# A change to a kernel

A Trainium2 kernel in raw Bass. Each change is traced through the code before it is run; then its result is given, and at the end why.

## The inputs

The reference program's inputs, by name, type and shape:

~~~text
x: float32 [4, 1024, 1024]
ctx_1024: float32 [4, 1024, 512]
L0_attn_Wa: float32 [64, 1024]
L0_attn_ba: float32 [64]
L0_attn_Wb: float32 [64, 1024]
L0_attn_bb: float32 [64]
L0_attn_Wout: float32 [1024, 64]
L0_attn_bout: float32 [1024]
L0_xattn_Wq: float32 [128, 512]
L0_xattn_bq: float32 [128]
L0_xattn_Wk: float32 [128, 512]
L0_xattn_bk: float32 [128]
L0_ffn_factors: float32 [8, 1024, 1024]
L0_ffn_bias: float32 [1024]
~~~

## The kernel

This version passes the check below.

~~~python
from contextlib import ExitStack
import concourse.bass as bass
from concourse import mybir
ALU = mybir.AluOpType
ACT = mybir.ActivationFunctionType
AX = mybir.AxisListType
F32 = mybir.dt.float32
F16 = mybir.dt.float16
I32 = mybir.dt.int32
P = 128
HALF = 512
EPS = 1e-5
XN_SCALE = 2.0 ** 10
PROB_SCALE = 2.0 ** 15
HS_SCALE = 2.0 ** 4
W_TOP = 2.0 ** 14
LEAD = dict(turn_ctx=19, project=18, q_tile=11, energy=10, scale_probs=9, probs=8, ln1=2, mixer=1, attend=0, ffn=-1)
EARLY = dict(ln1=7, norm1=6, turn1=5, gates=4, output=2, norm2=1, turn2=1)
LOADS = dict(ctx_load=21, x_load=3, store=-1, x_first=10, rows=6)
class Tile:
    def __init__(self, half, odd, first):
        self.half, self.odd, self.first = half, odd, first
    @property
    def n(self):
        return 2 * self.half + self.odd
class Slice:
    def __init__(self, half, odd, first):
        self.half, self.odd, self.first = half, odd, first
    def tile(self, lead, tiles, start=0):
        first = self.first + lead
        if not start <= first < tiles:
            return None
        odd = (self.odd + lead) % 2
        return Tile(self.half + (self.odd + lead - odd) // 2, odd, first)
    def step(self, name, tiles):
        if self.first == -EARLY[name]:
            return Tile(0, 0, 0)
        return self.tile(LEAD["ln1" if name in ("ln1", "norm1") else "mixer"], tiles, 1)
def walk(eng, leads, tiles, body, starts=None, counts=None, loops_from=None):
    starts, counts = starts or {}, counts or {}
    lo = min(starts.get(k, 0) - v for k, v in leads.items())
    hi = max(counts.get(k, tiles) - v for k, v in leads.items())
    def active(s):
        def state(k, v):
            t, t0 = s + v, starts.get(k, 0)
            return 0 if t < t0 or t >= counts.get(k, tiles) else (1 + t - t0 if t - t0 < 2 else 3)
        alone = s if s < 0 else None
        return (alone,) + tuple(state(k, v) for k, v in sorted(leads.items()))
    s = lo
    while s < hi:
        e = s
        while e < hi and active(e) == active(s):
            e += 1
        pairs = (e - s) // 2
        if pairs >= 2 and (loops_from is None or s >= loops_from):
            c, odd = s // 2, s % 2
            with eng.Fori(0, pairs) as i:
                body(Slice(i + c, odd, s))
                body(Slice(i + c + odd, 1 - odd, s + 1))
            s += 2 * pairs
        else:
            body(Slice(s // 2, s % 2, s))
            s += 1
def decoder_kernel(nc, x, ctx_in, wa, ba, wb, bb, wout, bout, wq, bq, wk, bk, factors, fbias, out):
    B, T, D = x.shape
    C = ctx_in.shape[2]
    S = wa.shape[0]
    R = factors.shape[0]
    TILES = B * T // P
    PER = T // P
    KD, KC = D // P, C // P
    assert 2 * S == P and wq.shape[0] == P and T == D == 2 * HALF and ctx_in.shape[1] == T and PER == 8
    CTX_FIRST = 8
    RSQRT_R = float(R) ** -0.5
    x_rows = x.rearrange("b (j p) d -> (b j) p d", p=P)
    ctx_rows = ctx_in.rearrange("b (j p) c -> (b j) p c", p=P)
    out_rows = out.rearrange("b (j p) d -> (b j) p d", p=P)
    f_rows = factors.rearrange("r (a k p) e -> r a p k e", k=2, p=P)
    F_PARTS = KD // 2
    with ExitStack() as stack:
        def sb(name, shape, dt=F32):
            return stack.enter_context(nc.sbuf_tensor(name, shape, dt))
        def sem(name):
            return stack.enter_context(nc.semaphore(name))
        def psum(name):
            return stack.enter_context(nc.psum_tensor(name, [P, 2 * HALF], F32))
        ps_attend, ps_ffn, ps_c, ps_t = psum("ps_attend"), psum("ps_ffn"), psum("ps_c"), psum("ps_t")
        pt_hi = sb("pt_hi", [P, 2, KD, T], F16)
        pt_lo = sb("pt_lo", [P, 2, KD, T], F16)
        f_store = sb("f_store", [P, KD + 2, D])
        x_in = sb("x_in", [P, 2, D])
        x_mid = sb("x_mid", [P, 2, D])
        x_out = sb("x_out", [P, 2, D])
        xn12, xn3 = sb("xn12", [P, D]), sb("xn3", [P, D])
        xn1T = sb("xn1T", [P, 2, D], F16)
        xn2T = sb("xn2T", [P, 2, D], F16)
        xn3T = sb("xn3T", [P, 2, 2, D], F16)
        ctx_nat = sb("ctx_nat", [P, 2, C])
        ctxT = sb("ctxT", [P, 2, C])
        qT = sb("qT", [P, 2, T])
        kT = sb("kT", [P, 2, T])
        q_tile = sb("q_tile", [P, 2, P])
        probs = sb("probs", [P, 2, T])
        wabT = sb("wabT", [P, 2, D], F16)
        woutT = sb("woutT", [P, 2, D], F16)
        wqT = sb("wqT", [P, C])
        wkT = sb("wkT", [P, C])
        wab_nat, wout_nat = x_mid[:, 0, :], x_mid[:, 1, :]
        wq_nat, wk_nat = x_out[:, 0, 0:C], x_out[:, 0, C:2 * C]
        ctx_first = [ap.rearrange("p a (b c) -> p (a b) c", c=C) for ap in (probs[:, :, :], x_in[:, :, :])]
        bout_all = sb("bout_all", [P, D])
        fbias_all = sb("fbias_all", [P, D])
        ident = sb("ident", [P, P])
        bq_col, bk_col = sb("bq_col", [P, 1]), sb("bk_col", [P, 1])
        bab_col = sb("bab_col", [P, 1])
        gate_a = sb("gate_a", [S, P])
        gate_b = sb("gate_b", [S, P])
        hs = gate_b
        hs_parts = sb("hs_parts", [P, P], F16)
        carry = sb("carry", [S, 1])
        keep = sb("keep", [S, TILES + 1])
        stats = sb("stats", [P, 3, 12])
        meanvar = sb("meanvar", [P, 3, 2])
        norm = sb("norm", [P, 3, 4])
        affine = sb("affine", [P, 2])
        f_most = sb("f_most", [P, F_PARTS])
        minus_half = sb("minus_half", [P, 1])
        neg_max = sb("neg_max", [P, 1])
        row_sum = sb("row_sum", [P, 1])
        row_inv = sb("row_inv", [P, 1])
        wab_s, wout_s, f_s = sb("wab_s", [P, 6]), sb("wout_s", [P, 6]), sb("f_s", [P, 6])
        wqk_loaded, wab_loaded, wout_loaded = sem("wqk_loaded"), sem("wab_loaded"), sem("wout_loaded")
        cols_loaded, rows_loaded = sem("cols_loaded"), sem("rows_loaded")
        f_loaded = [sem(f"f_loaded{a}") for a in range(F_PARTS)]
        x_loaded = [sem("x_loaded0"), sem("x_loaded1")]
        ctx_loaded = [sem("ctx_loaded0"), sem("ctx_loaded1")]
        ctx_first_loaded = [sem("ctx_first_loaded0"), sem("ctx_first_loaded1")]
        stored = [sem("stored0"), sem("stored1")]
        ident_ready, const_ready, gp_const_ready = sem("ident_ready"), sem("const_ready"), sem("gp_const_ready")
        w_psum, w_psum_read = sem("w_psum"), sem("w_psum_read")
        wab_step, wout_step, f_step = sem("wab_step"), sem("wout_step"), sem("f_step")
        w_rowmax, w_allmax, w_scaled, w_hi = (
            sem("w_rowmax"), sem("w_allmax"), sem("w_scaled"), sem("w_hi"))
        f_max, f_allmax, f_hi, f_lo = sem("f_max"), sem("f_allmax"), sem("f_hi"), sem("f_lo")
        wait_carrier = sem("wait_carrier")
        ctx_turned, ctxT_ready, qk_done, qk_ready = (
            sem("ctx_turned"), sem("ctxT_ready"), sem("qk_done"), sem("qk_ready"))
        q_tile_ready, energy_done, max_ready, exp_done, inv_ready, probs_ready = (
            sem("q_tile_ready"), sem("energy_done"), sem("max_ready"), sem("exp_done"), sem("inv_ready"),
            sem("probs_ready"))
        probs_turned, pt_hi_ready, pt_ready = sem("probs_turned"), sem("pt_hi_ready"), sem("pt_ready")
        ln_parts = [sem(f"ln{k}_parts") for k in range(3)]
        ln_stats = [sem(f"ln{k}_stats") for k in range(3)]
        ln_var = [sem(f"ln{k}_var") for k in range(3)]
        ln_rstd = [sem(f"ln{k}_rstd") for k in range(3)]
        ln_scales = [sem(f"ln{k}_scales") for k in range(3)]
        ln_done = [sem(f"ln{k}_done") for k in range(3)]
        xn_turned = [sem(f"xn{k}_turned") for k in range(3)]
        xn_hi = [sem(f"xn{k}_hi") for k in range(3)]
        xnT_ready = [sem(f"xn{k}T_ready") for k in range(3)]
        affine_done, res1_ready = sem("affine_done"), sem("res1_ready")
        ab_done, gates_ready, scan_done, hs_hi, hs_ready, carry_ready = (
            sem("ab_done"), sem("gates_ready"), sem("scan_done"), sem("hs_hi"), sem("hs_ready"), sem("carry_ready"))
        mixer_done, x1_ready = sem("mixer_done"), sem("x1_ready")
        attend_done, x2_ready, bias_added, ffn_done, out_ready = (
            sem("attend_done"), sem("x2_ready"), sem("bias_added"), sem("ffn_done"), sem("out_ready"))
        blocks8 = lambda ap: ap.rearrange("p (k m) -> p k m", m=P)
        wout_4d = wout_nat.rearrange("p (k a s) -> p k a s", k=KD, a=2)
        f_part = lambda k: f_store[:, k + 2, :].bitcast(F16)
        xns = (xn12, xn12, xn3)
        def parity(t):
            return (t.half // (PER // 2)) % 2
        def in_batch(t):
            return (t.half % (PER // 2)) * (2 * P) + t.odd * P
        def batch_tiles(t):
            return (t.half // (PER // 2)) * PER + PER
        def ps_probs(sl):
            return ps_c if sl.first > 1 else ps_ffn
        def ps_energy(t):
            return ps_attend if t.first < LEAD["energy"] and not t.odd else ps_c
        def ps_gates(t):
            return ps_t if t.first else ps_c
        def ps_xn1(t):
            return ps_t if t.first else ps_attend
        block = stack.enter_context(nc.Block())
        @block.sync
        def _(sp):
            sp.dma_start(wq_nat, wq).then_inc(wqk_loaded, 16)
            sp.dma_start(wk_nat, wk).then_inc(wqk_loaded, 16)
            for a in range(2):
                sp.dma_start(ctx_first[a], ctx_rows[4 * a:4 * a + 4].rearrange("j p c -> p j c"))\
                  .then_inc(ctx_first_loaded[a], 16)
            with nc.allow_non_contiguous_dma(reason="bias columns, 128 words each"):
                sp.dma_start(bq_col[:, :], bq.rearrange("(p a) -> p a", a=1)).then_inc(cols_loaded, 16)
                sp.dma_start(bk_col[:, :], bk.rearrange("(p a) -> p a", a=1)).then_inc(cols_loaded, 16)
                sp.dma_start(bab_col[0:S, :], ba.rearrange("(p a) -> p a", a=1)).then_inc(cols_loaded, 16)
                sp.dma_start(bab_col[S:P, :], bb.rearrange("(p a) -> p a", a=1)).then_inc(cols_loaded, 16)
            sp.dma_start(wab_nat[0:S, :], wa).then_inc(wab_loaded, 16)
            sp.dma_start(wab_nat[S:P, :], wb).then_inc(wab_loaded, 16)
            for copy in range(2):
                sp.dma_start(wout_4d[:, :, copy, :], wout.rearrange("(k p) s -> p k s", p=P)).then_inc(wout_loaded, 16)
            for t in range(2):
                sp.dma_start(ctx_nat[:, t, :], ctx_rows[CTX_FIRST + t]).then_inc(ctx_loaded[t], 16)
            def loads(sl):
                t = sl.tile(LOADS["ctx_load"], TILES, CTX_FIRST + 2)
                if t:
                    sp.wait_ge(ctx_turned, t.n - 1)
                    sp.dma_start(ctx_nat[:, t.odd, :], ctx_rows[t.n]).then_inc(ctx_loaded[t.odd], 16)
                if sl.tile(LOADS["x_first"], 1):
                    sp.wait_ge(ctx_turned, CTX_FIRST)
                    for n in range(2):
                        sp.dma_start(x_in[:, n, :], x_rows[n]).then_inc(x_loaded[n], 16)
                if sl.tile(LOADS["rows"], 1):
                    sp.dma_start(bout_all[:, :], bout.partition_broadcast(P)).then_inc(rows_loaded, 16)
                    sp.dma_start(fbias_all[:, :], fbias.partition_broadcast(P)).then_inc(rows_loaded, 16)
                t = sl.tile(LOADS["x_load"], TILES, 2)
                if t:
                    sp.wait_ge(x1_ready, t.n - 1)
                    sp.dma_start(x_in[:, t.odd, :], x_rows[t.n]).then_inc(x_loaded[t.odd], 16)
                t = sl.tile(LOADS["store"], TILES)
                if t:
                    sp.wait_ge(out_ready, t.n + 1)
                    sp.dma_start(out_rows[t.n], x_out[:, t.odd, :]).then_inc(stored[t.odd], 16)
            walk(sp, LOADS, TILES, loads, starts=dict(ctx_load=CTX_FIRST + 2, x_load=2), counts=dict(x_first=1, rows=1))
            for odd in range(2):
                sp.wait_ge(stored[odd], 16 * TILES // 2)
        @block.gpsimd
        def _(gp):
            gp.memset(ident[:, :], 0.0).then_inc(gp_const_ready, 1)
            gp.memset(minus_half[:, :], -0.5).then_inc(gp_const_ready, 1)
            gp.wait_ge(gp_const_ready, 2)
            gp.affine_select(out=ident[:, :], in_=ident[:, :], compare_op=ALU.not_equal, fill=1.0, base=0,
                             pattern=[[-1, P]], channel_multiplier=1).then_inc(ident_ready, 1)
            def carry_wait():
                gp.sem_inc(wait_carrier, 1)
            def scales(k, t):
                gp.wait_ge(ln_stats[k], t.n + 1)
                if t.first:
                    gp.wait_ge(ln_done[k], t.n)
                carry_wait()
                gp.tensor_scalar(norm[:, k, 0:1], meanvar[:, k, 1:2], EPS, XN_SCALE ** -2, ALU.add, ALU.mult)\
                  .then_inc(ln_var[k], 1)
                gp.wait_ge(ln_var[k], t.n + 1)
                gp.tensor_tensor(norm[:, k, 1:2], norm[:, k, 0:1], minus_half[:, :], ALU.pow).then_inc(ln_rstd[k], 1)
                gp.wait_ge(ln_rstd[k], t.n + 1)
                carry_wait()
                gp.tensor_scalar(norm[:, k, 2:3], meanvar[:, k, 0:1], norm[:, k, 1:2], -1.0, ALU.mult, ALU.mult)\
                  .then_inc(ln_scales[k], 1)
            chunks = [(r, a) for r in range(R) for a in range(F_PARTS)]
            def add_factors(n):
                for r, a in chunks[:n]:
                    part = f_store[:, 2 * a:2 * a + 2, :]
                    if r:
                        gp.wait_ge(f_loaded[a], 16 * r)
                        gp.dma_start(part, f_rows[r, a], accum_op=ALU.add).then_inc(f_loaded[a], 16)
                    else:
                        gp.dma_start(part, f_rows[r, a]).then_inc(f_loaded[a], 16)
                del chunks[:n]
            gp.wait_ge(wqk_loaded, 32)
            gp.wait_ge(ctx_first_loaded[0], 16)
            def body(sl):
                if sl.first < -11 or sl.first in (-5, -3):
                    add_factors(1)
                if sl.first == 0:
                    add_factors(3)
                if sl.first == -16:
                    gp.wait_ge(w_rowmax, 2)
                    gp.partition_all_reduce(wout_s[:, 1:2], wout_s[:, 0:1], P, bass.bass_isa.ReduceOp.max)\
                      .then_inc(w_allmax, 1)
                t = sl.step("turn1", TILES)
                if t:
                    gp.wait_ge(ln_done[0], t.n + 1)
                    carry_wait()
                    gp.tensor_scalar(affine[:, 0:1], norm[:, 0, 1:2], 1.0 / XN_SCALE, 1.0, ALU.mult, ALU.add)
                    gp.tensor_scalar(affine[:, 1:2], norm[:, 0, 2:3], 1.0 / XN_SCALE, 0.0, ALU.mult, ALU.add)\
                      .then_inc(affine_done, 1)
                    gp.wait_ge(affine_done, 2 * t.n + 1)
                    carry_wait()
                    gp.tensor_scalar(x_in[:, t.odd, :], x_in[:, t.odd, :], affine[:, 0:1], affine[:, 1:2],
                                     ALU.mult, ALU.add).then_inc(affine_done, 1)
                    if t.first == 0:
                        gp.wait_ge(rows_loaded, 32)
                    gp.wait_ge(affine_done, 2 * t.n + 2)
                    gp.tensor_tensor(x_in[:, t.odd, :], x_in[:, t.odd, :], bout_all[:, :], ALU.add)\
                      .then_inc(res1_ready, 1)
                t = sl.tile(LEAD["scale_probs"], TILES)
                if t:
                    gp.wait_ge(inv_ready, t.n + 1)
                    carry_wait()
                    gp.tensor_scalar(probs[:, t.odd, :], probs[:, t.odd, :], row_inv[:, :], PROB_SCALE, ALU.mult, ALU.mult)\
                      .then_inc(probs_ready, 1)
                if sl.first == 1:
                    gp.wait_ge(f_max, F_PARTS + 1)
                    gp.partition_all_reduce(f_s[:, 1:2], f_s[:, 0:1], P, bass.bass_isa.ReduceOp.max)\
                      .then_inc(f_allmax, 1)
                if -11 <= sl.first < 0:
                    add_factors(2 if sl.first in (-11, -9, -7, -2, -1) else 1)
                if sl.first == 0:
                    add_factors(2)
                t = sl.tile(LEAD["attend"], TILES)
                if t:
                    scales(2, t)
                t = sl.step("output", TILES)
                if t:
                    scales(1, t)
                t = sl.step("ln1", TILES)
                if t:
                    scales(0, t)
                if sl.first == 0:
                    add_factors(R * F_PARTS)
                t = sl.tile(LEAD["attend"], TILES)
                if t:
                    gp.wait_ge(x2_ready, t.n + 1)
                    if t.first >= 2:
                        gp.wait_ge(stored[t.odd], 16 * t.half)
                    gp.tensor_tensor(x_out[:, t.odd, :], x_mid[:, t.odd, :], fbias_all[:, :], ALU.add)\
                      .then_inc(bias_added, 1)
            walk(gp, LEAD, TILES, body, loops_from=0)
        @block.scalar
        def _(act):
            def high(out_ap, psum_ap, scale=1.0):
                return nc.scalar.activation(out_ap, psum_ap, ACT.Copy, scale=scale)
            act.wait_ge(w_psum, 1)
            nc.scalar.copy(wqT[:, :], ps_t[:, 0:C]).then_inc(w_psum_read, 1)
            nc.scalar.copy(wkT[:, :], ps_t[:, C:2 * C]).then_inc(w_psum_read, 1)
            def normalise(k, t, src):
                act.wait_ge(ln_scales[k], t.n + 1)
                if k == 1:
                    act.wait_ge(xn_turned[0], t.n + 1)
                elif t.first:
                    act.wait_ge(xn_turned[1 if k == 0 else 2], t.n)
                nc.scalar.activation(xns[k][:, :], src, ACT.Identity, bias=norm[:, k, 2:3], scale=norm[:, k, 1:2])\
                  .then_inc(ln_done[k], 1)
            def split_factors(ks):
                for k in ks:
                    if k < KD - 2:
                        act.wait_ge(f_lo, KD - 2 - k)
                    nc.scalar.activation(f_part(k)[:, 0:D], f_store[:, k, :], ACT.Copy, scale=f_s[:, 3:4])\
                      .then_inc(f_hi, 1)
            def body(sl):
                ta = sl.tile(LEAD["attend"], TILES)
                def high_probs():
                    t = sl.tile(LEAD["probs"], TILES)
                    if t:
                        act.wait_ge(probs_turned, t.n + 1)
                        if t.first > PER:
                            act.wait_ge(attend_done, t.n - PER)
                        high(pt_hi[:, parity(t), :, bass.ds(in_batch(t), P)], blocks8(ps_probs(sl)[:, :]))\
                            .then_inc(pt_hi_ready, 1)
                def exponentials():
                    t = sl.tile(LEAD["energy"], TILES)
                    if t:
                        act.wait_ge(max_ready, t.n + 1)
                        if t.first >= 2:
                            act.wait_ge(probs_turned, t.n - 1)
                        if t.first:
                            act.wait_ge(inv_ready, t.n)
                        nc.scalar.activation(probs[:, t.odd, :], ps_energy(t)[:, :], ACT.Exp, bias=neg_max[:, :],
                                             accum_out=row_sum[:, :]).then_inc(exp_done, 1)
                if sl.first == -LEAD["energy"]:
                    act.wait_ge(w_psum, 2)
                    high(wabT[:, 0, :], ps_ffn[:, :]).then_inc(w_hi, 1)
                    act.wait_ge(w_psum, 3)
                    high(woutT[:, 0, :], ps_attend[:, :]).then_inc(w_hi, 1)
                if sl.first == 2:
                    split_factors((KD - 3, KD - 4))
                t = sl.step("turn1", TILES)
                if t:
                    act.wait_ge(xn_turned[0], t.n + 1)
                    if t.first:
                        act.wait_ge(ab_done, t.n)
                    high(xn1T[:, 0, :], ps_xn1(t)[:, :]).then_inc(xn_hi[0], 1)
                if sl.first == 2:
                    split_factors(reversed(range(KD - 4)))
                t = sl.step("gates", TILES)
                if t:
                    act.wait_ge(ab_done, t.n + 1)
                    if t.first == 0:
                        act.wait_ge(cols_loaded, 64)
                    if t.first:
                        act.wait_ge(hs_ready, t.n)
                        act.wait_ge(carry_ready, t.n)
                    nc.scalar.activation(gate_a[:, :], ps_gates(t)[0:S, 0:P], ACT.Tanh, bias=bab_col[0:S, :],
                                         scale=wab_s[0:S, 4:5])
                    nc.scalar.activation(gate_b[:, :], ps_gates(t)[S:P, 0:P], ACT.Tanh, bias=bab_col[S:P, :],
                                         scale=wab_s[S:P, 4:5]).then_inc(gates_ready, 1)
                t = sl.tile(LEAD["turn_ctx"], TILES)
                if t:
                    act.wait_ge(ctx_turned, t.n + 1)
                    if t.first >= 2:
                        act.wait_ge(qk_done, t.n - 1)
                    nc.scalar.copy(ctxT[:, t.odd, :], ps_t[:, HALF:HALF + C]).then_inc(ctxT_ready, 1)
                if ta:
                    normalise(2, ta, x_mid[:, ta.odd, :])
                t = sl.tile(LEAD["project"], TILES)
                if t:
                    act.wait_ge(qk_done, t.n + 1)
                    if t.first == 0:
                        act.wait_ge(cols_loaded, 64)
                    if t.first > PER:
                        act.wait_ge(energy_done, t.n - PER)
                    for dst, at, bias in ((qT, 0, bq_col), (kT, P, bk_col)):
                        nc.scalar.activation(dst[:, parity(t), bass.ds(in_batch(t), P)], ps_t[:, at:at + P],
                                             ACT.Identity, bias=bias[:, :]).then_inc(qk_ready, 1)
                if ta:
                    act.wait_ge(xn_turned[2], ta.n + 1)
                    if ta.first >= 2:
                        act.wait_ge(ffn_done, ta.n - 1)
                    high(xn3T[:, ta.odd, 0, :], ps_t[:, :]).then_inc(xn_hi[2], 1)
                t = sl.step("norm2", TILES)
                if t:
                    normalise(1, t, x_mid[:, t.odd, :])
                if sl.first < -1:
                    exponentials()
                high_probs()
                t = sl.step("turn2", TILES)
                if t:
                    act.wait_ge(xn_turned[1], t.n + 1)
                    if t.first:
                        act.wait_ge(attend_done, t.n)
                    high(xn2T[:, 0, :], ps_t[:, :]).then_inc(xn_hi[1], 1)
                t = sl.step("norm1", TILES)
                if t:
                    normalise(0, t, x_in[:, t.odd, :])
                if sl.first >= -1:
                    exponentials()
                if sl.first == 1:
                    act.wait_ge(f_step, 4)
                    split_factors((KD - 1, KD - 2))
            walk(act, LEAD, TILES, body)
        @block.vector
        def _(dve):
            V = nc.vector
            V.memset(keep[:, :], 1.0).then_inc(const_ready, 1)
            dve.wait_ge(const_ready, 1)
            V.memset(keep[:, 0:TILES + 1:PER], 0.0)
            V.memset(carry[:, :], 0.0).then_inc(const_ready, 1)
            def power_scale(s, src, carried, step):
                V.tensor_scalar(s[:, 2:3], s[:, src:src + 1], 1e-30, None, ALU.max).then_inc(step, 1)
                dve.wait_ge(step, 1)
                V.tensor_scalar(s[:, 5:6].bitcast(I32), s[:, 2:3].bitcast(I32), 0x7F800000, None, ALU.bitwise_and)\
                 .then_inc(step, 1)
                dve.wait_ge(step, 2)
                V.tensor_scalar(s[:, 4:5], s[:, 5:6], carried / W_TOP, None, ALU.mult)
                V.tensor_scalar(s[:, 2:3], s[:, 5:6], 1.0 / W_TOP, None, ALU.mult).then_inc(step, 1)
                dve.wait_ge(step, 3)
                V.reciprocal(s[:, 3:4], s[:, 2:3]).then_inc(step, 1)
                dve.wait_ge(step, 4)
            dve.wait_ge(wab_loaded, 32)
            V.tensor_reduce(wab_s[:, 0:1], wab_nat, AX.X, ALU.max, apply_absolute_value=True)\
             .then_inc(w_rowmax, 1)
            dve.wait_ge(wout_loaded, 32)
            V.tensor_reduce(wout_s[:, 0:1], wout_nat, AX.X, ALU.max, apply_absolute_value=True)\
             .then_inc(w_rowmax, 1)
            dve.wait_ge(w_rowmax, 1)
            power_scale(wab_s, 0, 1.0 / XN_SCALE, wab_step)
            V.tensor_scalar(wab_nat, wab_nat, wab_s[:, 3:4], None, ALU.mult).then_inc(w_scaled, 1)
            dve.wait_ge(w_allmax, 1)
            power_scale(wout_s, 1, 1.0 / HS_SCALE, wout_step)
            V.tensor_scalar(wout_nat, wout_nat, wout_s[:, 3:4], None, ALU.mult).then_inc(w_scaled, 1)
            def low(out_ap, psum_ap, high_ap):
                return V.tensor_tensor(out_ap, psum_ap, high_ap, ALU.subtract)
            def moments(k, t, src):
                if t.first:
                    dve.wait_ge(ln_scales[k], t.n)
                for h in range(2):
                    V.bn_stats(stats[:, k, 6 * h:6 * h + 6], src[:, h * HALF:(h + 1) * HALF]).then_inc(ln_parts[k], 1)
                dve.wait_ge(ln_parts[k], 2 * t.n + 2)
                dve.sem_inc(wait_carrier, 1)
                V.bn_aggr(meanvar[:, k, :], stats[:, k, :]).then_inc(ln_stats[k], 1)
            def factors_max(parts):
                for a in parts:
                    dve.wait_ge(f_loaded[a], 16 * R)
                    V.tensor_reduce(f_most[:, a:a + 1], f_store[:, 2 * a:2 * a + 2, :], AX.XY, ALU.max,
                                    apply_absolute_value=True).then_inc(f_max, 1)
            def split_factors(ks):
                for k in ks:
                    dve.wait_ge(f_hi, KD - k)
                    V.scalar_tensor_tensor(f_part(k)[:, D:2 * D], f_store[:, k, :], f_s[:, 3:4],
                                           f_part(k)[:, 0:D], ALU.mult, ALU.subtract).then_inc(f_lo, 1)
            def body(sl):
                ta = sl.tile(LEAD["attend"], TILES)
                turn1, gates, output, turn2 = (sl.step(k, TILES) for k in ("turn1", "gates", "output", "turn2"))
                def ffn_result(t):
                    dve.wait_ge(ffn_done, t.n + 1)
                    dve.wait_ge(bias_added, t.n + 1)
                    V.scalar_tensor_tensor(x_out[:, t.odd, :], ps_ffn[:, :], f_s[:, 4:5], x_out[:, t.odd, :],
                                           ALU.mult, ALU.add).then_inc(out_ready, 1)
                def energy_max():
                    t = sl.tile(LEAD["energy"], TILES)
                    if t:
                        dve.wait_ge(energy_done, t.n + 1)
                        if t.first:
                            dve.wait_ge(exp_done, t.n)
                        V.tensor_reduce(neg_max[:, :], ps_energy(t)[:, :], AX.X, ALU.max, negate=True).then_inc(max_ready, 1)
                if sl.first == -LEAD["energy"]:
                    dve.wait_ge(w_hi, 1)
                    low(wabT[:, 1, :], ps_ffn[:, :], wabT[:, 0, :]).then_inc(w_psum_read, 1)
                    dve.wait_ge(w_hi, 2)
                    low(woutT[:, 1, :], ps_attend[:, :], woutT[:, 0, :]).then_inc(w_psum_read, 1)
                t = sl.tile(LEAD["scale_probs"], TILES)
                if t:
                    dve.wait_ge(exp_done, t.n + 1)
                    if t.first:
                        dve.wait_ge(probs_ready, t.n)
                    V.reciprocal(row_inv[:, :], row_sum[:, :]).then_inc(inv_ready, 1)
                t = sl.tile(LEAD["q_tile"], TILES)
                if t:
                    dve.wait_ge(qk_ready, 2 * t.n + 2)
                    if t.first >= 2:
                        dve.wait_ge(energy_done, t.n - 1)
                    V.tensor_copy(q_tile[:, t.odd, :], qT[:, parity(t), bass.ds(in_batch(t), P)]).then_inc(q_tile_ready, 1)
                if sl.first == 1:
                    factors_max(range(1, F_PARTS))
                    dve.wait_ge(f_max, F_PARTS)
                    V.tensor_reduce(f_s[:, 0:1], f_most[:, :], AX.X, ALU.max).then_inc(f_max, 1)
                if sl.first == 2:
                    split_factors(reversed(range(KD - 4, KD - 1)))
                if turn1:
                    dve.wait_ge(xn_hi[0], turn1.n + 1)
                    low(xn1T[:, 1, :], ps_xn1(turn1)[:, :], xn1T[:, 0, :]).then_inc(xnT_ready[0], 1)
                if sl.first == 2:
                    split_factors(reversed(range(KD - 4)))
                if ta:
                    dve.wait_ge(attend_done, ta.n + 1)
                    mid = x_mid[:, ta.odd, :]
                    V.scalar_tensor_tensor(mid, ps_attend[:, :], 1.0 / (XN_SCALE * PROB_SCALE), mid, ALU.mult, ALU.add)\
                     .then_inc(x2_ready, 1)
                if gates:
                    dve.wait_ge(gates_ready, gates.n + 1)
                    if gates.first == 0:
                        dve.wait_ge(const_ready, 2)
                    else:
                        dve.wait_ge(hs_ready, gates.n)
                        dve.wait_ge(carry_ready, gates.n)
                    V.tensor_tensor_scan(hs[:, :], gate_a[:, :], gate_b[:, :], carry[:, :], ALU.mult, ALU.add)\
                     .then_inc(scan_done, 1)
                    dve.wait_ge(scan_done, gates.n + 1)
                    if gates.first:
                        dve.wait_ge(mixer_done, gates.n)
                    V.tensor_scalar(hs_parts[0:S, :], hs[:, :], HS_SCALE, None, ALU.mult).then_inc(hs_hi, 1)
                    V.tensor_tensor(carry[:, :], hs[:, P - 1:P], keep[:, bass.ds(gates.n + 1, 1)], ALU.mult)\
                     .then_inc(carry_ready, 1)
                    dve.wait_ge(hs_hi, gates.n + 1)
                    V.scalar_tensor_tensor(hs_parts[S:P, :], hs[:, :], HS_SCALE, hs_parts[0:S, :],
                                           ALU.mult, ALU.subtract).then_inc(hs_ready, 1)
                if ta:
                    dve.wait_ge(x2_ready, ta.n + 1)
                    moments(2, ta, mid)
                if output:
                    dve.wait_ge(mixer_done, output.n + 1)
                    dve.wait_ge(res1_ready, output.n + 1)
                    if output.first >= 2:
                        dve.wait_ge(ln_done[2], output.n - 1)
                        dve.wait_ge(bias_added, output.n - 1)
                    V.scalar_tensor_tensor(x_mid[:, output.odd, :], ps_c[:, :], wout_s[:, 4:5], x_in[:, output.odd, :],
                                           ALU.mult, ALU.add).then_inc(x1_ready, 1)
                    dve.wait_ge(x1_ready, output.n + 1)
                    moments(1, output, x_mid[:, output.odd, :])
                if sl.first == 0:
                    factors_max((0,))
                if sl.first == 1:
                    dve.wait_ge(f_allmax, 1)
                    power_scale(f_s, 1, RSQRT_R / XN_SCALE, f_step)
                if sl.first == 2:
                    ffn_result(Tile(0, 0, 0))
                if ta:
                    dve.wait_ge(xn_hi[2], ta.n + 1)
                    low(xn3T[:, ta.odd, 1, :], ps_t[:, :], xn3T[:, ta.odd, 0, :]).then_inc(xnT_ready[2], 1)
                t = sl.step("ln1", TILES)
                if t:
                    dve.wait_ge(x_loaded[t.odd], 16 * t.half + 16)
                    moments(0, t, x_in[:, t.odd, :])
                if sl.first < -1:
                    energy_max()
                t = sl.tile(LEAD["probs"], TILES)
                if t:
                    dve.wait_ge(pt_hi_ready, t.n + 1)
                    cols = (slice(None), parity(t), slice(None), bass.ds(in_batch(t), P))
                    low(pt_lo[cols], blocks8(ps_probs(sl)[:, :]), pt_hi[cols]).then_inc(pt_ready, 1)
                if turn2:
                    dve.wait_ge(xn_hi[1], turn2.n + 1)
                    low(xn2T[:, 1, :], ps_t[:, :], xn2T[:, 0, :]).then_inc(xnT_ready[1], 1)
                t = sl.tile(LEAD["ffn"], TILES, 1)
                if t:
                    ffn_result(t)
                if sl.first >= -1:
                    energy_max()
                if sl.first == 1:
                    split_factors((KD - 1,))
            walk(dve, LEAD, TILES, body)
        @block.tensor
        def _(pe):
            mm = nc.tensor.matmul
            def turn(ps, src, n):
                for k in range(n):
                    last = nc.tensor.transpose(ps[:, k * P:(k + 1) * P], src[:, k * P:(k + 1) * P], ident[:, :])
                return last
            pe.wait_ge(ident_ready, 1)
            pe.wait_ge(wqk_loaded, 32)
            turn(ps_t, x_out[:, 0, :], 2 * KC).then_inc(w_psum, 1)
            def products(ps, stat, mov, ks, starts=True, stops=True):
                for k in ks:
                    for n, (a, b) in enumerate(((0, 0), (0, 1), (1, 0))):
                        last = mm(ps, stat(k, a), mov(k, b), start=(starts and k == ks[0] and n == 0),
                                  stop=(stops and k == ks[-1] and n == 2))
                return last
            def body(sl):
                ta, tf = sl.tile(LEAD["attend"], TILES), sl.tile(LEAD["ffn"], TILES, 1)
                turn1, gates, output, turn2 = (sl.step(k, TILES) for k in ("turn1", "gates", "output", "turn2"))
                tt, tc, te, tp = (sl.tile(LEAD[k], TILES) for k in ("turn_ctx", "project", "energy", "probs"))
                if te and te.first == 0:
                    pe.wait_ge(w_scaled, 1)
                    turn(ps_ffn, wab_nat, KD).then_inc(w_psum, 1)
                    pe.wait_ge(w_scaled, 2)
                    turn(ps_attend, wout_nat, KD).then_inc(w_psum, 1)
                def attend(h):
                    cols = slice(h * HALF, (h + 1) * HALF)
                    return products(ps_attend[:, cols], lambda k, a: xn2T[:, a, k * P:(k + 1) * P],
                                    lambda k, b: (pt_hi, pt_lo)[b][:, parity(ta), k, cols], range(KD))
                def ffn(t, h, half):
                    return products(ps_ffn[:, h * HALF:(h + 1) * HALF],
                                    lambda k, a: xn3T[:, t.odd, a, k * P:(k + 1) * P],
                                    lambda k, b: f_part(k)[:, b * D + h * HALF:b * D + (h + 1) * HALF],
                                    range(half * KD // 2, (half + 1) * KD // 2), half == 0, half == 1)
                def energies():
                    pe.wait_ge(q_tile_ready, te.n + 1)
                    pe.wait_ge(qk_ready, 2 * batch_tiles(te))
                    if te.first == 0:
                        pe.wait_ge(w_psum_read, 4)
                    elif te.first > LEAD["energy"]:
                        pe.wait_ge(exp_done, te.n)
                    elif te.first >= 2:
                        pe.wait_ge(exp_done, te.n - 1)
                    if sl.first == 1 - EARLY["turn1"]:
                        pe.wait_ge(xnT_ready[0], 1)
                    if sl.first == 1 - EARLY["gates"]:
                        pe.wait_ge(gates_ready, 1)
                    if output:
                        pe.wait_ge(x1_ready, output.n + 1)
                    if tp and ps_probs(sl) is ps_c:
                        pe.wait_ge(pt_ready, tp.n + 1)
                    for h in range(2):
                        last = mm(ps_energy(te)[:, h * HALF:(h + 1) * HALF], q_tile[:, te.odd, :],
                                  kT[:, parity(te), h * HALF:(h + 1) * HALF], start=True, stop=True)
                    last.then_inc(energy_done, 1)
                if ta:
                    pe.wait_ge(xnT_ready[1], ta.n + 1)
                    pe.wait_ge(pt_ready, batch_tiles(ta))
                    if ta.first:
                        pe.wait_ge(x2_ready, ta.n)
                    else:
                        pe.wait_ge(exp_done, LEAD["energy"] - 1)
                    attend(0)
                def turn_xn1():
                    pe.wait_ge(ln_done[0], turn1.n + 1)
                    if turn1.first:
                        pe.wait_ge(xnT_ready[1], turn1.n)
                    else:
                        pe.wait_ge(exp_done, te.n)
                    turn(ps_xn1(turn1), xn12, KD).then_inc(xn_turned[0], 1)
                if turn1 and turn1.first:
                    turn_xn1()
                if ta:
                    attend(1).then_inc(attend_done, 1)
                def gate_products():
                    pe.wait_ge(xnT_ready[0], gates.n + 1)
                    if gates.first == 0:
                        pe.wait_ge(exp_done, te.n)
                    products(ps_gates(gates)[:, 0:P], lambda k, a: wabT[:, a, k * P:(k + 1) * P],
                             lambda k, b: xn1T[:, b, k * P:(k + 1) * P], range(KD)).then_inc(ab_done, 1)
                if gates and gates.first:
                    gate_products()
                if tt:
                    if tt.first < CTX_FIRST:
                        a, b = divmod(tt.first, 4)
                        source = ctx_first[a][:, b, :]
                        pe.wait_ge(ctx_first_loaded[a], 16)
                    else:
                        source = ctx_nat[:, tt.odd, :]
                        pe.wait_ge(ctx_loaded[tt.odd], 16 * (tt.half - CTX_FIRST // 2) + 16)
                    if tt.first:
                        pe.wait_ge(ctxT_ready, tt.n)
                    else:
                        pe.wait_ge(w_psum_read, 2)
                    turn(ps_t[:, HALF:2 * HALF], source, KC).then_inc(ctx_turned, 1)
                if sl.first == 2:
                    pe.wait_ge(xnT_ready[2], 1)
                    pe.wait_ge(pt_ready, LEAD["probs"] + 2)
                    pe.wait_ge(f_lo, KD)
                    ffn(Tile(0, 0, 0), 0, 0)
                    ffn(Tile(0, 0, 0), 0, 1)
                elif tf:
                    pe.wait_ge(xnT_ready[2], tf.n + 1)
                    pe.wait_ge(out_ready, tf.n)
                    ffn(tf, 0, 0)
                if output:
                    pe.wait_ge(hs_ready, output.n + 1)
                    if te:
                        pe.wait_ge(exp_done, te.n)
                    elif sl.tile(LEAD["scale_probs"], TILES):
                        pe.wait_ge(exp_done, TILES)
                    for h in range(2):
                        for part in range(2):
                            last = mm(ps_c[:, h * HALF:(h + 1) * HALF], hs_parts[:, :],
                                      woutT[:, part, h * HALF:(h + 1) * HALF], start=(part == 0), stop=(part == 1))
                    last.then_inc(mixer_done, 1)
                if tc:
                    pe.wait_ge(ctxT_ready, tc.n + 1)
                    if tc.first:
                        pe.wait_ge(qk_ready, 2 * tc.n)
                    else:
                        pe.wait_ge(w_psum_read, 2)
                    for at, w in ((0, wqT), (P, wkT)):
                        for k in range(KC):
                            last = mm(ps_t[:, at:at + P], w[:, k * P:(k + 1) * P],
                                      ctxT[:, tc.odd, k * P:(k + 1) * P], start=(k == 0), stop=(k == KC - 1))
                    last.then_inc(qk_done, 1)
                if sl.first == 2:
                    ffn(Tile(0, 0, 0), 1, 0)
                    ffn(Tile(0, 0, 0), 1, 1).then_inc(ffn_done, 1)
                elif tf:
                    ffn(tf, 0, 1)
                if ta:
                    pe.wait_ge(ln_done[2], ta.n + 1)
                    if tc:
                        pe.wait_ge(qk_ready, 2 * tc.n + 2)
                    if tt:
                        pe.wait_ge(ctxT_ready, tt.n + 1)
                    turn(ps_t, xn3, KD).then_inc(xn_turned[2], 1)
                if te and sl.first < -1:
                    energies()
                if tp:
                    pe.wait_ge(probs_ready, tp.n + 1)
                    if ps_probs(sl) is ps_c:
                        if output:
                            pe.wait_ge(x1_ready, output.n + 1)
                    elif tp.first:
                        pe.wait_ge(pt_ready, tp.n)
                    else:
                        pe.wait_ge(w_psum_read, 4)
                    turn(ps_probs(sl), probs[:, tp.odd, :], KD).then_inc(probs_turned, 1)
                if turn1 and turn1.first == 0:
                    turn_xn1()
                if gates and gates.first == 0:
                    gate_products()
                if sl.first == 2:
                    pe.wait_ge(xnT_ready[2], tf.n + 1)
                    pe.wait_ge(out_ready, tf.n)
                    ffn(tf, 0, 0)
                    ffn(tf, 0, 1)
                elif tf:
                    ffn(tf, 1, 0)
                if turn2:
                    pe.wait_ge(ln_done[1], turn2.n + 1)
                    if ta:
                        pe.wait_ge(xnT_ready[2], ta.n + 1)
                    else:
                        pe.wait_ge(qk_ready, 2 * tc.n + 2)
                        pe.wait_ge(ctxT_ready, tt.n + 1)
                    turn(ps_t, xn12, KD).then_inc(xn_turned[1], 1)
                if sl.first == 2:
                    ffn(tf, 1, 0)
                if tf:
                    ffn(tf, 1, 1).then_inc(ffn_done, 1)
                if te and sl.first >= -1:
                    energies()
            walk(pe, LEAD, TILES, body)
_INS = ['x', 'ctx_1024', 'L0_attn_Wa', 'L0_attn_ba', 'L0_attn_Wb', 'L0_attn_bb', 'L0_attn_Wout', 'L0_attn_bout',
        'L0_xattn_Wq', 'L0_xattn_bq', 'L0_xattn_Wk', 'L0_xattn_bk', 'L0_ffn_factors', 'L0_ffn_bias']
def kernel(**inputs):
    import numpy as np
    import concourse.bacc as bacc
    from concourse.bass_utils import run_bass_kernel_spmd
    nc = bacc.Bacc("TRN2", target_bir_lowering=False, num_devices=1)
    arrays, args = {}, []
    for name in _INS:
        a = np.ascontiguousarray(inputs[name])
        arrays[f"in_{name}"] = a
        args.append(nc.dram_tensor(f"in_{name}", a.shape, mybir.dt.from_np(a.dtype), kind="ExternalInput").ap())
    shape = inputs['x'].shape
    args.append(nc.dram_tensor("out_0", shape, F32, kind="ExternalOutput").ap())
    decoder_kernel(nc, *args)
    r = run_bass_kernel_spmd(nc, [arrays], core_ids=[0])
    return r.results[0]["out_0"]
~~~

## The check

Each version is built for the chip and then run in the instruction-level simulator with its race detector on. The run must end, and the outputs must be finite and agree with the reference within bounds. A version can fail by a data race, a semaphore race, a deadlock, NaN or inf, wrong values, a read of memory that it has not written, or a refusal by the build. The simulator fills memory that was never written with NaN and refuses most reads of bytes that still belong to an earlier tile. The race detector takes semaphore waits and drains, with what follows from them, as order. Queue order serves between TensorE's matmuls and transposes, except in the row-tile case below; on another engine it does not order a compute instruction's write after an earlier compute instruction's read, whatever the distance. It also counts as data races, when nothing orders them, two engines on one PSUM bank and 32-partition quadrant, reads included; two matmuls from different row tiles of one tiling mode into one bank and quadrant; and two Pool instructions in which different Q7 cores both read or both write the same 16 partitions, the cores being counted from each operand's start partition. A wait on an engine's compute instruction covers its earlier compute instructions. Most reads of SBUF or PSUM bytes last written under another tensor's name are refused, padding included.

## Change 1, to the kernel above

~~~diff
--- before.py
+++ after.py
@@ -16,7 +16,7 @@
 W_TOP = 2.0 ** 14
 LEAD = dict(turn_ctx=19, project=18, q_tile=11, energy=10, scale_probs=9, probs=8, ln1=2, mixer=1, attend=0, ffn=-1)
 EARLY = dict(ln1=7, norm1=6, turn1=5, gates=4, output=2, norm2=1, turn2=1)
-LOADS = dict(ctx_load=21, x_load=3, store=-1, x_first=10, rows=6)
+LOADS = dict(ctx_load=21, x_load=3, store=-1, x_first=9, rows=6)
 class Tile:
     def __init__(self, half, odd, first):
         self.half, self.odd, self.first = half, odd, first
@@ -399,7 +399,7 @@
                         act.wait_ge(cols_loaded, 64)
                     if t.first > PER:
                         act.wait_ge(energy_done, t.n - PER)
-                    for dst, at, bias in ((qT, 0, bq_col), (kT, P, bk_col)):
+                    for dst, at, bias in ((qT, 2 * P * t.odd, bq_col), (kT, 2 * P * t.odd + P, bk_col)):
                         nc.scalar.activation(dst[:, parity(t), bass.ds(in_batch(t), P)], ps_t[:, at:at + P],
                                              ACT.Identity, bias=bias[:, :]).then_inc(qk_ready, 1)
                 if ta:
@@ -619,10 +619,11 @@
                     return products(ps_attend[:, cols], lambda k, a: xn2T[:, a, k * P:(k + 1) * P],
                                     lambda k, b: (pt_hi, pt_lo)[b][:, parity(ta), k, cols], range(KD))
                 def ffn(t, h, half):
+                    first = 1 if t.first == 0 and h == 0 else 0
                     return products(ps_ffn[:, h * HALF:(h + 1) * HALF],
                                     lambda k, a: xn3T[:, t.odd, a, k * P:(k + 1) * P],
                                     lambda k, b: f_part(k)[:, b * D + h * HALF:b * D + (h + 1) * HALF],
-                                    range(half * KD // 2, (half + 1) * KD // 2), half == 0, half == 1)
+                                    range(half * KD // 2, (half + 1) * KD // 2), half == first, half != first)
                 def energies():
                     pe.wait_ge(q_tile_ready, te.n + 1)
                     pe.wait_ge(qk_ready, 2 * batch_tiles(te))
@@ -687,9 +688,10 @@
                 if sl.first == 2:
                     pe.wait_ge(xnT_ready[2], 1)
                     pe.wait_ge(pt_ready, LEAD["probs"] + 2)
+                    pe.wait_ge(f_lo, KD // 2)
+                    ffn(Tile(0, 0, 0), 0, 1)
                     pe.wait_ge(f_lo, KD)
                     ffn(Tile(0, 0, 0), 0, 0)
-                    ffn(Tile(0, 0, 0), 0, 1)
                 elif tf:
                     pe.wait_ge(xnT_ready[2], tf.n + 1)
                     pe.wait_ge(out_ready, tf.n)
@@ -707,11 +709,11 @@
                     last.then_inc(mixer_done, 1)
                 if tc:
                     pe.wait_ge(ctxT_ready, tc.n + 1)
-                    if tc.first:
-                        pe.wait_ge(qk_ready, 2 * tc.n)
+                    if tc.first >= 2:
+                        pe.wait_ge(qk_ready, 2 * tc.n - 2)
                     else:
                         pe.wait_ge(w_psum_read, 2)
-                    for at, w in ((0, wqT), (P, wkT)):
+                    for at, w in ((2 * P * tc.odd, wqT), (2 * P * tc.odd + P, wkT)):
                         for k in range(KC):
                             last = mm(ps_t[:, at:at + P], w[:, k * P:(k + 1) * P],
                                       ctxT[:, tc.odd, k * P:(k + 1) * P], start=(k == 0), stop=(k == KC - 1))
~~~

### Trace

1. Hunks in order:
- `x_first=9` moves the two first `x_in` loads on SP from slice -10 to slice -9 (`x_in`, `x_loaded`, wait on `ctx_turned`).
- ACT's projection read of `ps_t` starts at column 0 for even tiles and `2 * P` = 256 for odd ones (`qT`, `kT`, `qk_ready`).
- `ffn` gets a local `first`, which alters start and stop flags for tile 0, h 0, in `ps_ffn`.
- In slice 2 the half-1 products go first, after a new `pe.wait_ge(f_lo, KD // 2)`.
- PE's projection writes the same alternating columns, and its wait falls from `2 * tc.n` to `2 * tc.n - 2`, starting at tile 2.

2. SP hunk. The leads give slice -11 for ctx tile 10, -10 for tile 11 and -9 for tile 12. At slice -9 SP waits `ctx_turned >= 11`, then `>= CTX_FIRST` (8), then loads x. Could SP's stall starve `moments(0, ...)`? The first `ln1` step is in slice -7 and waits `x_loaded[0] >= 16`. `ctx_turned` 11 is PE's turn of tile 10 in slice -9, whose load SP issued in slice -11. That turn needs nothing from `x_in`. The old data of `x_in` is `ctx_first[1]`, tiles 4..7, read by PE turns that `ctx_turned >= 8` covers. Negative slices stand alone in `walk`, so the tile with `counts=1` appears exactly once. This closes.

3. Sizes for `ps_t`. `ctx_first` reshapes 2048 words into 4 rows of C, so C = 512 and KC = 4. `ps_t` has 1024 fp32 columns per partition, two banks: columns 0..511 and 512..1023. Even projections use 0..255 and odd ones 256..511. Both column ranges lie in the first bank. Context turns use 512..1023, the second bank. The column indices of writer and reader agree: Q at 0 or 256, K at 128 or 384. In loops `t.odd` is a Python constant, so the slices are static.

4. Does the lower wait still keep PE off the bank that ACT reads? The former line `pe.wait_ge(qk_ready, 2 * tc.n)` made ACT finish both reads of tile n-1 first. The new one covers only tile n-2. Other waits must be searched, beginning with the first trips.

PE, slice -19: turn tile 0 into the second bank, `ctx_turned` 1.
PE, slice -18: turn tile 1 after `ctxT_ready >= 1`; project tile 0 after `ctxT_ready >= 1` and `w_psum_read >= 2`; writes columns 0..255; `qk_done` 1.
PE, slice -17: turn tile 2 after `pe.wait_ge(ctxT_ready, tt.n)` = 2; project tile 1 after `ctxT_ready >= 2` and, since `tc.first` is 1, `w_psum_read >= 2`; writes columns 256..511.

ACT, slice -19: copy to `ctxT` slot 0, `ctxT_ready` 1.
ACT, slice -18: copy to slot 1, `ctxT_ready` 2; then `act.wait_ge(qk_done, 1)`, `cols_loaded >= 64`, and two activations reading columns 0..255, `qk_ready` 1 and 2.

The increment of `ctxT_ready` to 2 precedes those two reads in ACT's program. PE's waits in slice -17 are met before the reads of tile 0 are known to be done. `w_psum_read >= 2` was met earlier still, by the weight copies. `ctx_first_loaded[0]` comes from SP. Nothing in PE's path to project 1 waits on `qk_ready`.

5. Other orders that might help: `energies` begins in slice -10, and `turn2` and `ta`, which wait `qk_ready` for the current `tc`, begin in slice -1 and slice 0. None exists in slice -17. So ACT's reads of `ps_t[:, 0:P]` and `ps_t[:, P:2P]` for tile 0 and PE's writes of `ps_t[:, 256:512]` for tile 1 are unordered, on the same bank and on all four quadrants. The Trainium skill's PSUM page says a TensorE write and a ScalarE read on one bank and 32-partition quadrant collide even at disjoint columns, and guarding must be by bank. The check counts this as a data race.

6. A middle trip: slice -14, tc = 4. PE waits `ctxT_ready >= 5` and `qk_ready >= 6`, tiles 0..2. ACT posts `ctxT_ready` 5 in slice -15 ahead of its reads of tile 3. The same hole. In slices from 1 on, `if tc: pe.wait_ge(qk_ready, 2 * tc.n + 2)` before `turn(ps_t, xn3, KD)` of the preceding slice closes it, so the last trips are ordered. The fault belongs to the early slices.

7. The `ffn` flags. Tile 0, h 0: `first` = 1, so half 1 has starts True and stops False, and half 0 has starts False and stops True. Issued in the order half 1, half 0, this makes one good group. Tile 0, h 1: `first` = 0, half 0 starts and half 1 stops, issued in that order. For tf, `first` = 0 as before. h 0 and h 1 lie in separate banks of `ps_ffn`.

8. Is `f_lo >= 4` enough for half 1? It reads k = 4..7. DVE splits k = 7 in slice 1, then 6, 5, 4 in slice 2, raising `f_lo` to 4. Each split waits `f_hi >= KD - k`, so the high part is covered too. Later splits write `f_part(3)` and below, `f_store` rows 5 and down; `f_part(4)` is row 6. No overlap, and `f_lo >= KD` still precedes half 0. The early wait depends on nothing that PE issues later: splits 6, 5, 4 precede DVE's `xn_hi[0]` wait. This closes.

9. Progress elsewhere: the reduced wait only removes a dependency, and ACT's `ctxT` slot reuse still waits `qk_done >= t.n - 1`. No deadlock appears. Values would be right if the bank overlap were harmless.

10. Weighing: the alternating columns avoid a byte overlap but not a bank overlap. The missing order exists on every schedule from project 1 on, and precedes all other changed work. The forecast is a failure by a data race on the first bank of `ps_t`, PE's projection of tile 1 against ACT's read of tile 0.

Verdict before the run: it fails with a data race (chance of passing: 4 in 100).

### Result

The version failed with a data race.

~~~text
PsumBankConflict: PSUM bank conflict (core 0): Activation READ(ps_t) and the earlier PE WRITE(ps_t) both use PSUM bank 6, partitions 0-31, and nothing orders them: the earlier instruction is PE instruction #36 and engine Activation is only synchronized with PE instructions through #24.
Prior Instruction I-3488 :  PE Matmult out=[dt.float32@ps_t_set+384:[[1024, 128], [1, 128]]] in=[dt.float32@ctxT_set+896:[[1024, 128], [1, 128]], dt.float32@wkT_set+384:[[512, 128], [1, 128]]] start_tensor_calc=False stop_tensor_calc=True tile_size=(128, 128) tile_position=(0, 0)  update:S[qk_done]++1
Current Instruction I-1158 : ACT Activation wait:S[cols_loaded]>=64 out=[dt.float32@qT_set:[[2048, 128], [1, 128]]] in=[dt.float32@ps_t_set:[[1024, 128], [1, 128]], dt.float32@bq_col_set:[[1, 128], [1, 1]], 1, 0] func=ActivationFunctionType.Identity  update:S[qk_ready]++1
~~~

## Trying a fix

Steps 4 and 5 found it. Counted from 1, PE #24 ends project 0; #36 ends project 1, writing `ps_t+384` from `ctxT+896`, against ACT's tile-0 read at `ps_t+0`. The lowered `qk_ready` wait is the fault; context turns fill the other bank, so restore it.

~~~diff
--- before.py
+++ after.py
@@ -710,6 +710,6 @@
                 if tc:
                     pe.wait_ge(ctxT_ready, tc.n + 1)
-                    if tc.first >= 2:
-                        pe.wait_ge(qk_ready, 2 * tc.n - 2)
+                    if tc.first:
+                        pe.wait_ge(qk_ready, 2 * tc.n)
                     else:
                         pe.wait_ge(w_psum_read, 2)
~~~

Each projection after the first now waits for both ACT reads of the tile before it, whatever columns they use. ACT reaches those reads after `ctxT_ready` and `qk_done` increments that PE has already issued, so no cycle arises. The alternating columns, early x loads and reordered tile-0 products stay. The remaining risk is a hidden fault in the partial `f_lo` wait or the earlier x loads; both trace clean, so a pass is likely. Chance of passing: 94 in 100.

The patched version passed the check.

The run confirms that the restored wait clears the race in the simulator; the patched version was not run on a chip. It cures the fault, keeping the x loads and `ffn` order but giving up projecting beside ACT's reads of the previous tile, so alternating columns gain nothing. Early odd projections could instead use `ps_c`, idle before slice -9. The forecast's "increments that PE has already issued" is false for `ctxT_ready`: ACT raises it. Its "early x loads" and "earlier x loads" are false too: `x_first=9` issues them one slice later than before.

## Why change 1 failed

The Trainium skill's PSUM page gives the deciding rule: two engines may not use one bank and quadrant at once, disjoint columns included. In the kernel before the change, `qk_ready >= 2 * tc.n` enforced it between ACT's reads of one projection and PE's writes of the next. A chip would be harmed if the accesses overlap: `PSUM_COLLISION` and wrong data for the reader.

The trace in hindsight. The forecast was right. Step 4 decided it, by noting that `ctxT_ready` 2 precedes ACT's reads of tile 0; step 5 supplied the bank rule and the exact pair of the message. Step 10 is false in "on every schedule from project 1 on": the waits on `qk_ready` that step 6 found in later slices, and the same wait before `turn2` in slice -1, order the projections from slice 0 (tile 18) on. In slice -2 the wait `exp_done >= 8` before the mixer's product also orders project 16 after the reads of tile 15. The patched version differs only in the projection's wait, so it keeps the x loads in slice -9 and the half-1-first `ffn` order, and its pass bears out steps 2, 7 and 8 in the simulator.

To carry over. When a change double-buffers PSUM by columns and loosens the wait to two tiles back, check that the two slots lie in different 2 KiB banks or different 32-partition quadrants. If they do not, check that the remaining waits still follow the other engine's reads of the previous tile, and not an increment it posts before them.
